# Slot-table construction cut into pieces, two gate/up banks for the last two tiles of the second pass, and the last tile's shared down projection moved behind the first slot's gate/up

A Trainium2 kernel in raw Bass, reviewed for correctness before it was run.

## The reference

~~~python
import numpy as np
import jax
import jax.numpy as jnp
def _softmax(x, axis=-1):
    return jax.nn.softmax(x, axis=axis)
def _gelu(x):
    return jax.nn.gelu(x, approximate=True)
def _silu(x):
    return jax.nn.silu(x)
def _sigmoid(x):
    return jax.nn.sigmoid(x)
def _layernorm(x, axis=-1, eps=1e-05):
    m = jnp.mean(x, axis=axis, keepdims=True)
    v = jnp.var(x, axis=axis, keepdims=True)
    return (x - m) / jnp.sqrt(v + eps)
def _scatter_add(tgt, idx, src, axis=0):
    return tgt.at[idx].add(src)
def _segment_sum(src, seg, n):
    return jax.ops.segment_sum(src, seg, n)
kernel_name = 'mk_macaron_d1_jaxref_r8_247ae2'
def setup_inputs(seed: int=0):
    np.random.seed(seed)
    _w = jnp.asarray
    def _L0_attn_setup():
        import jax, jax.numpy as jnp
        import numpy as np
        N_HEAD = 16
        def _phi(x):
            return jax.nn.silu(x) + 1.0
        key = jax.random.key(seed)
        ks = jax.random.split(key, 8)
        B, T, D = (8, 512, 128)
        s = 0.02
        return {'x': jax.random.normal(ks[0], (B, T, D), jnp.float32), 'Wq': jax.random.normal(ks[1], (D, D), jnp.float32) * s, 'bq': jax.random.normal(ks[2], (D,), jnp.float32) * s, 'Wk': jax.random.normal(ks[3], (D, D), jnp.float32) * s, 'Wv': jax.random.normal(ks[4], (D, D), jnp.float32) * s, 'bv': jax.random.normal(ks[5], (D,), jnp.float32) * s, 'Wo': jax.random.normal(ks[6], (D, D), jnp.float32) * s, 'bo': jax.random.normal(ks[7], (D,), jnp.float32) * s}
    _L0_attn_in = _L0_attn_setup()
    def _L0_ffn_setup():
        import jax, jax.numpy as jnp
        import numpy as np
        B, S, H = (2, 256, 128)
        E_ROUTED = 8
        TOP_K = 2
        I = 256
        key = jax.random.key(seed)
        ks = jax.random.split(key, 9)
        s = 0.02
        return {'x': jax.random.normal(ks[0], (B, S, H), dtype=jnp.float32), 'shared_gate': jax.random.normal(ks[1], (I, H), dtype=jnp.float32) * s, 'shared_up': jax.random.normal(ks[2], (I, H), dtype=jnp.float32) * s, 'shared_down': jax.random.normal(ks[3], (H, I), dtype=jnp.float32) * s, 'gate_w': jax.random.normal(ks[4], (E_ROUTED, H, I), dtype=jnp.float32) * s, 'up_w': jax.random.normal(ks[5], (E_ROUTED, H, I), dtype=jnp.float32) * s, 'down_w': jax.random.normal(ks[6], (E_ROUTED, I, H), dtype=jnp.float32) * s, 'router_w': jax.random.normal(ks[7], (E_ROUTED, H), dtype=jnp.float32) * s, 'routing_bias': jnp.zeros((E_ROUTED,), dtype=jnp.float32)}
    _L0_ffn_in = _L0_ffn_setup()
    _d = {'L0_attn_x': _L0_attn_in['x'], 'L0_attn_Wq': _L0_attn_in['Wq'], 'L0_attn_bq': _L0_attn_in['bq'], 'L0_attn_Wk': _L0_attn_in['Wk'], 'L0_attn_Wv': _L0_attn_in['Wv'], 'L0_attn_bv': _L0_attn_in['bv'], 'L0_attn_Wo': _L0_attn_in['Wo'], 'L0_attn_bo': _L0_attn_in['bo'], 'L0_ffn_shared_gate': _L0_ffn_in['shared_gate'], 'L0_ffn_shared_up': _L0_ffn_in['shared_up'], 'L0_ffn_shared_down': _L0_ffn_in['shared_down'], 'L0_ffn_gate_w': _L0_ffn_in['gate_w'], 'L0_ffn_up_w': _L0_ffn_in['up_w'], 'L0_ffn_down_w': _L0_ffn_in['down_w'], 'L0_ffn_router_w': _L0_ffn_in['router_w'], 'L0_ffn_routing_bias': _L0_ffn_in['routing_bias']}
    _x0 = _d['L0_attn_x']
    _d['L0_attn_x'] = jax.random.normal(jax.random.fold_in(jax.random.key(seed), 1), (32, 256, 128), dtype=_x0.dtype)
    del _x0
    return _d
def reference(L0_attn_x, L0_attn_Wq, L0_attn_bq, L0_attn_Wk, L0_attn_Wv, L0_attn_bv, L0_attn_Wo, L0_attn_bo, L0_ffn_shared_gate, L0_ffn_shared_up, L0_ffn_shared_down, L0_ffn_gate_w, L0_ffn_up_w, L0_ffn_down_w, L0_ffn_router_w, L0_ffn_routing_bias):
    def _L0_attn_ref(x, Wq, bq, Wk, Wv, bv, Wo, bo):
        import jax, jax.numpy as jnp
        import numpy as np
        N_HEAD = 16
        def _phi(x):
            return jax.nn.silu(x) + 1.0
        B, T, D = x.shape
        H = N_HEAD
        Dh = D // H
        scale = Dh ** (-0.25)
        q = x @ Wq.T + bq
        k = x @ Wk.T
        v = x @ Wv.T + bv
        q = q.reshape(B, T, H, Dh).transpose(0, 2, 1, 3) * scale
        k = k.reshape(B, T, H, Dh).transpose(0, 2, 1, 3) * scale
        v = v.reshape(B, T, H, Dh).transpose(0, 2, 1, 3)
        phi_q = _phi(q)
        phi_k = _phi(k)
        kv = jnp.einsum('bhtd,bhte->bhde', phi_k, v)
        out = jnp.einsum('bhtd,bhde->bhte', phi_q, kv)
        wv = out.transpose(0, 2, 1, 3).reshape(B, T, D)
        return wv @ Wo.T + bo
    def _L0_ffn_ref(x, shared_gate, shared_up, shared_down, gate_w, up_w, down_w, router_w, routing_bias):
        import jax, jax.numpy as jnp
        import numpy as np
        B, S, H = (2, 256, 128)
        E_ROUTED = 8
        TOP_K = 2
        I = 256
        b, s, h = x.shape
        shared = jnp.einsum('bsi,hi->bsh', jax.nn.silu(jnp.einsum('bsh,ih->bsi', x, shared_gate)) * jnp.einsum('bsh,ih->bsi', x, shared_up), shared_down)
        logits = jnp.einsum('bsh,eh->bse', x, router_w) + routing_bias
        probs = jax.nn.sigmoid(logits)
        scores, indices = jax.lax.top_k(probs, TOP_K)
        scores = scores / jnp.sum(scores, axis=-1, keepdims=True)
        t = b * s
        xf = x.reshape(t, h)
        idx = indices.reshape(t, TOP_K)
        sc = scores.reshape(t, TOP_K)
        w = jnp.zeros((t, E_ROUTED), dtype=x.dtype)
        w = w.at[jnp.arange(t)[:, None], idx].add(sc)
        g = jax.nn.silu(jnp.einsum('th,ehi->tei', xf, gate_w))
        u = jnp.einsum('th,ehi->tei', xf, up_w)
        combined = jnp.einsum('tei,eih,te->th', g * u, down_w, w)
        return shared + combined.reshape(b, s, h)
    x = L0_attn_x
    x = x + 0.5 * _L0_ffn_ref(_layernorm(x, axis=-1), L0_ffn_shared_gate, L0_ffn_shared_up, L0_ffn_shared_down, L0_ffn_gate_w, L0_ffn_up_w, L0_ffn_down_w, L0_ffn_router_w, L0_ffn_routing_bias)
    x = x + _L0_attn_ref(_layernorm(x, axis=-1), L0_attn_Wq, L0_attn_bq, L0_attn_Wk, L0_attn_Wv, L0_attn_bv, L0_attn_Wo, L0_attn_bo)
    x = x + 0.5 * _L0_ffn_ref(_layernorm(x, axis=-1), L0_ffn_shared_gate, L0_ffn_shared_up, L0_ffn_shared_down, L0_ffn_gate_w, L0_ffn_up_w, L0_ffn_down_w, L0_ffn_router_w, L0_ffn_routing_bias)
    return x
_drawn_inputs = setup_inputs
def setup_inputs(seed=0):
    import zlib
    import numpy as np
    out = dict(_drawn_inputs(seed))
    spreads = {'L0_ffn_routing_bias': (0.0, 0.8)}
    factors = {'L0_attn_bq': 22.833,
     'L0_attn_bo': 8.0,
     'L0_ffn_shared_gate': 8.0,
     'L0_ffn_shared_up': 8.0,
     'L0_ffn_shared_down': 8.0,
     'L0_ffn_gate_w': 8.0,
     'L0_ffn_up_w': 8.0,
     'L0_ffn_down_w': 8.0,
     'L0_ffn_router_w': 8.0}
    for name, (base, spread) in spreads.items():
        noise = np.random.default_rng([zlib.crc32(name.encode()), seed]).standard_normal(out[name].shape)
        drawn = base * np.exp(spread * noise) if base else spread * noise
        out[name] = jnp.asarray(drawn.astype(out[name].dtype))
    for name, factor in factors.items():
        out[name] = (out[name] * factor).astype(out[name].dtype)
    return out
~~~

## The kernel before

This version passed the check below.

Parts that the change does not touch are left out, as marked.

~~~python
from contextlib import ExitStack
import concourse.bass as bass
from concourse import mybir
F32 = mybir.dt.float32
F32R = mybir.dt.float32r
BF16 = mybir.dt.bfloat16
I32 = mybir.dt.int32
ALU = mybir.AluOpType
ACT = mybir.ActivationFunctionType
AX_X = mybir.AxisListType.X
P = 128
SUB = 4
TT = P * SUB
JS = 2
ROWS = P * JS
EXPERTS = 9
ROUTED = EXPERTS - 1
PICKS = 2
INNER = 256
HALVES = INNER // P
WIDE = 2 * INNER + HALVES * P
HEADS = 16
HEAD = P // HEADS
EPS = 1e-5
SCALE = float(HEAD) ** -0.25
Y_RING = 2
ROW_RING = 6
OUT_RING = 4
NUMBER, WEIGHT = P, P + 1
ROW = P + 2
SEND_RING = 6
XT_RING = 4
SEND_TO_RING = 4
TILES = 16
BATCHES = (((0,), (1,)) + tuple((t, t + 1) for t in range(2, TILES, 2)),
           tuple((t,) for t in range(TILES)))
MOST = max(len(b) for b in BATCHES[0]) * SUB
BATCH_OF = [[b for b, ts in enumerate(bs) for _ in ts] for bs in BATCHES]
FFN, ATTN = "ffn", "attention"
LAG_T, LAG_G = 1, 2
LEAVE = 8
LATE, LAST_GROUP = 10, 12
LATE_TURN = {10: -2, 11: -1, 12: 3, 13: 4, 14: 5, 15: 6}
TURNS = range(-2, TILES + LAG_G + 1)
def norm_calls():
    calls = [[(FFN, 0, t) for t in ts] for ts in ((0,), (1,), (2, 3), (4, 5, 6, 7), (8, 9, 10, 11), (12, 13, 14, 15))]
    calls += [[(ATTN, 1, t) for t in range(t0, t0 + 4)] for t0 in range(0, LAST_GROUP, 4)]
    for t in range(TILES):
        calls.append([(FFN, 1, t)])
        if t == LATE_TURN[TILES - 1]:
            calls.append([(ATTN, 1, a) for a in range(LAST_GROUP, TILES)])
    return calls
NORMS = norm_calls()
NORM_OF = {item: (q, i) for q, items in enumerate(NORMS) for i, item in enumerate(items)}
WIDEST = max(len(items) for items in NORMS) * SUB
TRANSPOSED = [(FFN, 0, t) for t in range(TILES)] + [
    item for i in TURNS for item in ((ATTN, 1, i + 2), (FFN, 1, i - LAG_T)) if 0 <= item[2] < TILES]
TR = {item: m for m, item in enumerate(TRANSPOSED)}
ROUTE_STEPS = 26
LOGITS_READ, MASK_STEP, SAFE_STEP, RECIP_STEP, RANKS_READ = 2, 14, 17, 18, 20
NORM_STEPS, POWER_STEPS = 10, 2
POWER_AFTER = 4
STEPS_OF = [POWER_STEPS if items[0][:2] == (FFN, 1) else NORM_STEPS for items in NORMS]
STEPS_BEFORE = [sum(STEPS_OF[:q]) for q in range(len(NORMS) + 1)]
CUBIC = 5.0 / 3.0
HALF_RSQRT_MAGIC = float(0x5F3759DF - 0x400000)
OUT_OF_RANGE = -1e30
PAD_BLOCKS = 2 * ROUTED - 1
ROUND = 1.5 * 2.0 ** 23
FIRST_SLOTS, COUNTED = 6, 4
FIRST_STEPS, PAIR_STEPS, TABLE_STEPS = 19, 21, 60
FULL_SLOTS, HALF_SLOTS = 65, 6
WARM_UP = 22
MIXED_AT = (7, 11, 17)
SLOTS = FULL_SLOTS + len(MIXED_AT)
MIXED_WEIGHTS_AFTER = (6, 8, 14)
FIRST_TABLE = 16
ROWS_TILE, RESULTS_TILE = 10, 12
def wait_count(eng, sem, value):
    if value > 0:
        eng.wait_ge(sem, value)
def macaron(nc, x_in, w_experts, router_wT, routing_bias, w_attn, bq, bv, bo, out):
    tokens = x_in.shape[0]
    tiles = TILES
    assert tokens == tiles * TT
    slots, entries = SLOTS, FULL_SLOTS + HALF_SLOTS
# ... lines 87 to 92 left out
    x_rows = nc.dram_tensor("x_rows", (ROUTED * region + (ROUTED - 1) * ROWS, ROW), F32, kind="Internal").ap()
    y_rows = nc.dram_tensor("y_rows", (nobody + PAD_BLOCKS * ROWS, P), F32, kind="Internal").ap()
    y_tiles = y_rows[0:nobody].rearrange("(n w p s) d -> n p w (s d)", w=PICKS, p=P, s=SUB)
    with ExitStack() as ctx:
        def sb(name, shape, dt=F32):
            return ctx.enter_context(nc.sbuf_tensor(name, shape, dt))
        def bank(name):
            return ctx.enter_context(nc.psum_tensor(name, [P, 512], F32))
        def sem(name):
            return ctx.enter_context(nc.semaphore(name))
# ... lines 103 to 233 left out
        shared_bank, rank_bank = y_bank
        proj_bank = [g_bank[1], u_bank[1]]
        kv_bank, kvo_bank = rank_bank[:, 0:2 * P], rank_bank[:, 2 * P:4 * P]
        att_bank = shared_bank
# ... lines 238 to 254 left out
        table_step, padded, nobody_region = sem("table_step"), sem("padded"), sem("nobody_region")
        gu_psum, silu_done, h_done = sem("gu_psum"), sem("silu_done"), sem("h_done")
        shared_psum, shared_added = sem("shared_psum"), sem("shared_added")
        rows_loaded, slot_gu_done = sems(ROW_RING, "rows_loaded"), sem("slot_gu_done")
# ... lines 259 to 266 left out
        proj_psum = sem("proj_psum")
        q_silu_done, k_silu_done, v_done = sem("q_silu_done"), sem("k_silu_done"), sem("v_done")
        phi_q_done, phi_k_done = sem("phi_q_done"), sem("phi_k_done")
        kv_psum, kv_done, kvo_psum, kvo_done = sem("kv_psum"), sem("kv_done"), sem("kvo_psum"), sem("kvo_done")
        att_psum, x_attended = sem("att_psum"), sem("x_attended")
        stored = sem("stored")
        SPLIT_ROUTER, SPLIT_ATTN = 1, EXPERTS + 2
# ... lines 274 to 288 left out
            return xT_hi[t % XT_RING], xT_lo[t % XT_RING]
        def norm_of(item, j):
            q, i = NORM_OF[item]
            k = i * SUB + j
            if item[0] == ATTN:
                k = item[2] * SUB + j
                return attn_shift[:, k:k + 1], attn_rstd[:, k:k + 1]
            return shift[q % 2][:, k:k + 1], rstd[q % 2][:, k:k + 1]
        def stats_ring(q):
            return 2 if NORMS[q][0] == (ATTN, 1, LAST_GROUP) else q % 2
        def normalised_after(item):
            return STEPS_BEFORE[NORM_OF[item][0] + 1]
        def batch_no(f, b):
            return f * len(BATCHES[0]) + b
        def slot_of(f, s):
            return f * slots + s
        def mixed(n):
            return n % slots in MIXED_AT
        def mixed_before(n):
            return sum(mixed(m) for m in range(n))
        def full_before(n):
            return n - mixed_before(n)
        def entry(s):
            return s - sum(m < s for m in MIXED_AT)
        def half_entries(s):
            first = FULL_SLOTS + 2 * MIXED_AT.index(s)
            return first, first + 1
        def place_of(e):
            return next(s for s in range(slots) if not mixed(s) and entry(s) == e)
        def rows_count(n):
            return sum(32 if mixed(m) else 16 for m in range(n % ROW_RING, n + 1, ROW_RING))
# ... lines 320 to 347 left out
        def _(sp):
# ... lines 349 to 368 left out
            def load_tables(f, first, last):
                sp.wait_ge(table_step, f * TABLE_STEPS + (FIRST_TABLE if first == 0 else TABLE_STEPS))
                for k, table in enumerate((row_table, w_table)):
                    sp.dma_start(table[0:1, first:last], slot_int[first:last, k:k + 1]).then_inc(tables_loaded, 16)
# ... lines 373 to 406 left out
            for f in range(2):
# ... lines 408 to 410 left out
                for s in range(FIRST_SLOTS):
                    load_rows(f, s)
                sp.wait_ge(table_step, f * TABLE_STEPS + FIRST_STEPS + 1)
                for e in range(ROUTED):
                    end = sp.value_load(pad_table[0:1, e:e + 1], min_val=e * region, max_val=(e + 1) * region - ROWS)
# ... lines 416 to 447 left out
        def _(pool):
# ... lines 449 to 481 left out
            def ffn_tile(f, t):
# ... lines 483 to 487 left out
                for w in range(PICKS):
                    for j in range(SUB):
                        k = i * SUB + j
                        pool.indirect_dma_start(
                            x_rows, bass.IndirectOffsetOnAxis(ap=send_to[b % SEND_TO_RING][:, w, k:k + 1], axis=0),
                            send[ring_of(f, t)][:, w, j, :], None).then_inc(sent[ring_of(f, t)], 16)
                        if f == 1 and w * SUB + j + 1 == POWER_AFTER and t + LAG_G < tiles:
                            deviation(t + LAG_G)
            def slot_tile(f, s):
                n = slot_of(f, s)
# ... lines 498 to 504 left out
            for f in range(2):
                if f == 1:
                    for t in range(LAG_G):
                        deviation(t)
                for t in range(tiles):
# ... lines 510 to 513 left out
        def _(act):
# ... lines 515 to 517 left out
            def high(item):
                kind, f, t = item
                act.wait_ge(xT_psum, TR[item] + 1)
                if kind == ATTN:
                    wait_count(act, proj_psum, 3 * (t - 1))
                elif f * tiles + t >= XT_RING:
                    act.wait_ge(gu_psum, 2 * (f * tiles + t - XT_RING) + 2)
                act.activation(xT_of(item)[0][:], tr_bank[:], ACT.Copy).then_inc(xT_hi_done, 1)
            def normalise(t):
                item = (ATTN, 1, t)
                act.wait_ge(norm_step, normalised_after(item))
                wait_count(act, xT_psum, TR[(ATTN, 1, t - 2)] + 1 if t > 1 else 0)
                for j in range(SUB):
                    bias, scale = norm_of(item, j)
                    last = act.activation(xn[t % 2][:, j, :], x_sub(t, j), ACT.Identity, bias=bias, scale=scale)
                last.then_inc(xn_done, 1)
            def silu(n, c):
                act.wait_ge(gu_psum, 2 * n + c + 1)
                wait_count(act, h_done, 2 * n + c - 1)
                act.activation(silu_g[c][:], g_bank[c if n < tiles else 0][:], ACT.Silu).then_inc(silu_done, 1)
            def send_normalised(f, t):
                item = (FFN, f, t)
                act.wait_ge(norm_step, normalised_after(item))
                wait_count(act, sent[ring_of(f, t)], sent_count(f, t - SEND_RING))
                if f == 1 and t == (RESULTS_TILE - tiles) % SEND_RING:
                    for m in range(slots - OUT_RING, slots):
                        act.wait_ge(y_sent[m % OUT_RING], y_sent_count(m))
                for j in range(SUB):
                    bias, scale = norm_of(item, j)
                    last = act.activation(send[ring_of(f, t)][:, 0, j, 0:P], x_sub(t, j), ACT.Identity, bias=bias,
                                          scale=scale)
                last.then_inc(send_xn_done, 1)
# ... lines 550 to 553 left out
            def route_silu(f, b):
                n = len(BATCHES[f][b]) * SUB
                act.wait_ge(route_step, batch_no(f, b) * ROUTE_STEPS + SAFE_STEP)
                act.activation(score_silu[:, :, 0:n], score_safe[:, :, 0:n], ACT.Silu).then_inc(score_silu_done, 1)
            def normalise_batch(f, b):
                for t in BATCHES[f][b]:
                    send_normalised(f, t)
                    send_second(f, t)
            def dispatch():
# ... lines 563 to 567 left out
                for b, ts in enumerate(BATCHES[f]):
                    ahead = BATCHES[f][b + 1] if b + 1 < len(BATCHES[f]) else ()
                    if ahead:
                        high((FFN, f, ahead[0]))
                    for c in range(HALVES):
                        silu(f * tiles + ts[0], c)
                    route_silu(f, b)
                    if len(ahead) > 1:
                        high((FFN, f, ahead[1]))
                    if len(ts) > 1:
                        for c in range(HALVES):
# ... lines 579 to 612 left out
            def slot_silu(f, s):
# ... lines 614 to 616 left out
                if s == 0:
                    act.wait_ge(h_done, 2 * (f + 1) * tiles)
                act.activation(silu_g[n % 2][:], g_bank[n % 2][:], ACT.Silu).then_inc(slot_silu_done, 1)
            def slot_stage(f):
                act.wait_ge(split_lo, split_expert(ROUTED))
# ... lines 622 to 630 left out
            def k_silu(t, h_):
# ... lines 632 to 634 left out
                act.activation(phi_k[t % 2][:, 2 * h_:2 * h_ + 2, :],
                               proj_bank[(3 * t + h_) % 2][:].rearrange("p (j n) -> p j n", j=2)[:, :, 0:P],
                               ACT.Silu, scale=SCALE).then_inc(k_silu_done, 1)
            def k_plus(t):
                act.wait_ge(k_silu_done, 2 * t + 2)
                k_all = phi_k[t % 2].rearrange("p s d -> p (s d)")
                act.activation(k_all, k_all, ACT.Identity, bias=ones[:, 0:1]).then_inc(phi_k_done, 1)
            def q_silu(t):
# ... lines 643 to 646 left out
                act.activation(phi_q[t % 2][:], proj_bank[(3 * t + 2) % 2][:], ACT.Silu, bias=bq_scaled[:, 0:1],
                               scale=SCALE).then_inc(q_silu_done, 1)
            def q_plus(t):
                act.wait_ge(q_silu_done, t + 1)
                act.activation(phi_q[t % 2][:], phi_q[t % 2][:], ACT.Identity, bias=ones[:, 0:1]).then_inc(phi_q_done, 1)
            def kvo_out(t):
# ... lines 653 to 655 left out
            def middle():
                normalise(0)
                normalise(1)
                for i in TURNS:
# ... lines 660 to 679 left out
                    if g:
                        silu(tiles + i - LAG_G, 1)
                    if 1 < i + 4 < tiles:
                        normalise(i + 4)
# ... lines 684 to 692 left out
        def _(pe):
# ... lines 694 to 712 left out
            def router(f, t):
                b = BATCH_OF[f][t]
                i = (t - BATCHES[f][b][0]) * SUB
                pe.wait_ge(xT_lo_done, TR[(FFN, f, t)] + 1)
                if i == 0 and batch_no(f, b) > 0:
                    pe.wait_ge(route_step, (batch_no(f, b) - 1) * ROUTE_STEPS + (RANKS_READ if f else LOGITS_READ))
                for j in range(SUB):
# ... lines 720 to 725 left out
            def ranks(f, b):
                n = len(BATCHES[f][b]) * SUB
                mask_ = mask[len(BATCHES[f][b])]
                pe.wait_ge(route_step, batch_no(f, b) * ROUTE_STEPS + MASK_STEP)
                out_ap = ranks_at[f][:, 0:(n + 1) * ROUTED]
                pe.matmul(out_ap, before[:], mask_[:].rearrange("p s e -> p (s e)"), start=True, stop=False)
                for j in range(n):
                    last = pe.matmul(out_ap[:, (j + 1) * ROUTED:].rearrange("p (s e) -> p s e", e=ROUTED), all_ones[:],
                                     mask_[:, j, :].unsqueeze(1).to_broadcast([P, n - j, ROUTED]),
                                     start=False, stop=(j == n - 1))
                last.then_inc(ranks_psum, 1)
            def gate_up(n, c, par):
                k = c if n < tiles else 0
                wait_count(pe, h_done, 2 * n + c - (1 if n < tiles else 0))
                w = w_gu[:, 0]
                xs = (xT_hi[par][:], xT_lo[par][:])
                g, u = slice(c * P, (c + 1) * P), slice(INNER + c * P, INNER + (c + 1) * P)
                three(g_bank[k][:], (w[:, 0, g], w[:, 1, g]), xs)
                three(u_bank[k][:], (w[:, 0, u], w[:, 1, u]), xs).then_inc(gu_psum, 1)
            def down_shared(f, t):
                n = f * tiles + t
                if n == 0:
                    pe.wait_ge(down_loaded, 16)
                pe.wait_ge(h_done, 2 * n + 2)
                wait_count(pe, shared_added, n)
                if f == 1:
                    pe.wait_ge(x_attended, min(t + LAG_G + 2, tiles))
                for j in range(SUB):
                    s = slice(j * P, (j + 1) * P)
# ... lines 755 to 761 left out
            def dispatch():
# ... lines 763 to 768 left out
                for b, ts in enumerate(BATCHES[f]):
                    ahead = BATCHES[f][b + 1] if b + 1 < len(BATCHES[f]) else ()
                    if ahead:
                        transpose_x((FFN, f, ahead[0]))
                    gate_up_tile(f, ts[0])
                    if b > 0:
                        down_shared(f, ts[0] - 1)
                    ranks(f, b)
                    if ahead:
                        router(f, ahead[0])
                    if len(ahead) > 1:
                        transpose_x((FFN, f, ahead[1]))
                    if len(ts) > 1:
                        gate_up_tile(f, ts[1])
                        down_shared(f, ts[0])
                    if len(ahead) > 1:
                        router(f, ahead[1])
            def slot_transpose(f, s):
                n = slot_of(f, s)
                pe.wait_ge(rows_loaded[n % ROW_RING], rows_count(n))
                wait_count(pe, slot_hi_done, n - 1)
                wait_count(pe, slot_lo_done, full_before(n - 1) if n > 1 else 0)
                for j in range(JS):
                    last = pe.transpose(slot_tr[n % 2][:, j * P:(j + 1) * P], rows[f][n % ROW_RING][:, j, 0:P], ident[:])
                last.then_inc(slot_xT_psum, 1)
            def slot_gate_up(f, s):
                n = slot_of(f, s)
                par = n % 2
                pe.wait_ge(slot_lo_done, full_before(n + 1))
                pe.wait_ge(slot_gu_done, full_before(n + 1))
                wait_count(pe, slot_h_done, n - 1)
                w = slot_gu[par]
                xs = (xT_hi[par][:, 0:ROWS], xT_lo[par][:, 0:ROWS])
                for bank_, base, signal in ((g_bank[par], 0, slot_g_psum), (u_bank[par], INNER, slot_u_psum)):
                    for c in range(HALVES):
                        i = slice(base + c * P, base + (c + 1) * P)
                        last = three(bank_[:, c * ROWS:(c + 1) * ROWS], (w[:, 0, i], w[:, 1, i]), xs)
                    last.then_inc(signal, 1)
            def mixed_gate_up(f, s):
                n = slot_of(f, s)
                par = n % 2
                q = f * len(MIXED_AT) + MIXED_AT.index(s)
                pe.wait_ge(slot_hi_done, n + 1)
                pe.wait_ge(mixed_w_loaded[q % 2], mixed_w_count(q))
                wait_count(pe, slot_h_done, n - 1)
                for bank_, base, signal in ((g_bank[par], 0, slot_g_psum), (u_bank[par], INNER, slot_u_psum)):
                    for c in range(HALVES):
                        for j in range(JS):
# ... lines 817 to 827 left out
                if s == 0:
                    pe.wait_ge(shared_added, (f + 1) * tiles)
                for j in range(JS):
                    for c in range(HALVES):
                        last = pe.matmul(y_bank[par][:, j * P:(j + 1) * P],
                                         h[par][0][:, c * ROWS + j * P:c * ROWS + (j + 1) * P],
                                         w_dn[:, bass.ds(e[j % len(e)], 1), c, :].rearrange("p e n -> p (e n)"),
                                         start=(c == 0), stop=(c == HALVES - 1))
                last.then_inc(slot_y_psum, 1)
            def slot_stage(f):
                pe.wait_ge(route_step, batch_no(f + 1, 0) * ROUTE_STEPS)
                slot_transpose(f, 0)
                down_shared(f, tiles - 1)
                for s in range(slots):
                    if s + 1 < slots:
                        slot_transpose(f, s + 1)
                    if mixed(s):
                        mixed_gate_up(f, s)
                    else:
                        slot_gate_up(f, s)
                    if s > 0:
                        slot_down(f, s - 1)
                slot_down(f, slots - 1)
            def project(t, h_):
                hi, lo = xT_of((ATTN, 1, t))
                if h_ == 0:
                    pe.wait_ge(xT_lo_done, TR[(ATTN, 1, t)] + 1)
                    wait_count(pe, v_done, 2 * t)
                else:
                    wait_count(pe, q_silu_done, t)
                for j in range(2):
                    s = slice((2 * h_ + j) * P, (2 * h_ + j + 1) * P)
                    last = three(proj_bank[(3 * t + h_) % 2][:, j * 2 * P:(j + 1) * 2 * P], (hi[:, s], lo[:, s]),
                                 (attn_hi[:, P:3 * P], attn_lo[:, P:3 * P]))
                last.then_inc(proj_psum, 1)
            def query(t):
                hi, lo = xT_of((ATTN, 1, t))
                pe.wait_ge(v_done, 2 * t + 1)
                three(proj_bank[(3 * t + 2) % 2][:], (attn_hi[:, 0:P], attn_lo[:, 0:P]), (hi[:], lo[:])).then_inc(proj_psum, 1)
            def key_value(t):
                pe.wait_ge(phi_k_done, t + 1)
                pe.wait_ge(v_done, 2 * t + 2)
                wait_count(pe, kvo_done, t)
                for b in range(2):
# ... lines 872 to 880 left out
            def attend(t):
                pe.wait_ge(kvo_done, t + 1)
                pe.wait_ge(phi_q_done, t + 1)
                wait_count(pe, x_attended, t)
                pe.wait_ge(shared_added, tiles + max(0, t - LAG_G - 1))
                if t == 0:
                    pe.wait_ge(bo_ready, 5)
# ... lines 888 to 893 left out
            def middle():
                for i in TURNS:
                    attn, proj, g, tr = 0 <= i < tiles, 0 <= i + 1 < tiles, 0 <= i - LAG_G < tiles, 0 <= i - LAG_T < tiles
                    if i == 0:
                        pe.wait_ge(y_out_done, slots)
# ... lines 899 to 904 left out
                    if g:
                        ranks(1, i - LAG_G)
                    if g:
                        gate_up(tiles + i - LAG_G, 0, (i - LAG_G) % XT_RING)
                    if attn:
                        times_wo(i)
# ... lines 911 to 932 left out
        def _(dve):
            stats_made = [0]
            stats_at = {}
            def norm_stats(item):
                kind, f, t = item
                q, i = NORM_OF[item]
                if kind == FFN and f == 0 and t in x_waits:
                    dve.wait_ge(*x_waits[t])
                if kind == FFN and f == 1:
# ... lines 942 to 999 left out
                                         in1=rstd[q % 2][:, 0:SUB], op0=ALU.mult, op1=ALU.mult).then_inc(norm_step, 1)
            def norm(q):
                for item in NORMS[q]:
                    norm_stats(item)
                normaliser(q, 0, NORM_STEPS)
            def low(item):
                hi, lo = xT_of(item)
                dve.wait_ge(xT_hi_done, TR[item] + 1)
                dve.tensor_tensor(lo[:], tr_bank[:], hi[:].bitcast(F32), ALU.subtract).then_inc(xT_lo_done, 1)
            def multiply(n, c):
                dve.wait_ge(silu_done, 2 * n + c + 1)
                wait_count(dve, shared_psum, n - 1)
                dve.tensor_tensor(h[n % 2][c][:], silu_g[c][:], u_bank[c if n < tiles else 0][:],
                                  ALU.mult).then_inc(h_done, 1)
            def add_shared(f, t):
                dve.wait_ge(shared_psum, f * tiles + t + 1)
                dve.scalar_tensor_tensor(out=x_tile(t), in0=shared_bank[:], scalar=0.5, in1=x_tile(t), op0=ALU.mult,
                                         op1=ALU.add).then_inc(shared_added, 1)
            def split_low(e):
                dve.wait_ge(split_hi, split_expert(e))
                dve.tensor_tensor(w_gu[:, e, 1, :], w_raw[e % 2][:], w_gu[:, e, 0, :].bitcast(F32),
                                  ALU.subtract).then_inc(split_lo, 1)
            def route(f, b, first, last):
                ts = BATCHES[f][b]
                n = len(ts) * SUB
# ... lines 1025 to 1134 left out
            def first_table(f, first, last):
# ... lines 1136 to 1139 left out
                for k in range(first, last):
                    if k == 0:
                        dve.wait_ge(route_step, batch_no(f, nb) * ROUTE_STEPS)
                    else:
                        dve.wait_ge(table_step, f * TABLE_STEPS + k)
                    if k == 0:
                        op = dve.scalar_tensor_tensor(out=by_cell(blocks[:, 0:width]), in0=filled[:, 0:nb + 1, :],
# ... lines 1147 to 1199 left out
                    op.then_inc(table_step, 1)
            def whole_table(f, first, last):
                nb = len(BATCHES[f])
                n_cells = nb * ROUTED
# ... lines 1204 to 1208 left out
                for k in range(first, last):
                    if k == 0:
                        dve.wait_ge(route_step, batch_no(f + 1, 0) * ROUTE_STEPS)
                    dve.wait_ge(table_step, f * TABLE_STEPS + FIRST_STEPS + k)
                    if k == 0:
                        op = dve.tensor_copy(pad_table[:], filled[0:1, nb, :])
# ... lines 1215 to 1308 left out
                    if k == 37:
                        op = dve.tensor_reduce(slot_sum[:], slot_value[:, :, 0:end + 1], AX_X, ALU.add)
                    if k == 38:
                        op = dve.scalar_tensor_tensor(out=slot_sum[:, 0:1], in0=place_in_list[:], scalar=float(ROWS),
                                                      in1=slot_sum[:, 0:1], op0=ALU.mult, op1=ALU.add)
                    if k == 39:
                        op = dve.scalar_tensor_tensor(out=slot_sum[:, 0:1], in0=second_rows[:], scalar=of_split[:, 0:1],
                                                      in1=slot_sum[:, 0:1], op0=ALU.mult, op1=ALU.add)
                    if k == 40:
                        dve.wait_ge(tables_loaded, tables_count(f, 0))
                        op = dve.tensor_copy(slot_int[:], slot_sum[:])
                    op.then_inc(table_step, 1)
            def add_pick(f, t, w):
                n = f * tiles + t
                if w == 0:
                    dve.wait_ge(y_loaded[t % Y_RING], (n // Y_RING + 1) * 16)
                else:
                    dve.wait_ge(first_added, n + 1)
                dve.tensor_tensor(x_tile(t), y_in[t % Y_RING][:, w, :], x_tile(t), ALU.add).then_inc((first_added, both_added)[w], 1)
            def multiply_tile(f, t):
                for c in range(HALVES):
                    multiply(f * tiles + t, c)
            def dispatch():
                f = 0
                norm(0)
# ... lines 1334 to 1336 left out
                for b, ts in enumerate(BATCHES[f]):
                    ahead = BATCHES[f][b + 1] if b + 1 < len(BATCHES[f]) else ()
                    route(f, b, 0, MASK_STEP)
                    if ahead:
                        low((FFN, f, ahead[0]))
                    multiply_tile(f, ts[0])
                    route(f, b, MASK_STEP, ROUTE_STEPS)
                    row_tails(f, b)
                    if ts[0] == COUNTED:
                        first_table(f, 0, FIRST_STEPS)
                        mixed_constants()
                    if not ahead:
                        whole_table(f, 0, 1)
                    if len(ahead) > 1:
                        low((FFN, f, ahead[1]))
                    if b + 2 < len(BATCHES[f]) and NORM_OF[(FFN, f, BATCHES[f][b + 2][0])][1] == 0:
                        norm(NORM_OF[(FFN, f, BATCHES[f][b + 2][0])][0])
                    if b > 0:
                        add_shared(f, ts[0] - 1)
                    if len(ts) > 1:
                        multiply_tile(f, ts[1])
                        add_shared(f, ts[0])
                    for t in ts:
                        if 1 <= t < EXPERTS:
                            split_low(t)
                        if t == tiles - 3:
                            dve.wait_ge(split_hi, SPLIT_ATTN)
                            dve.tensor_tensor(attn_lo[:], attn_raw[:, 0:3 * P], attn_hi[:].bitcast(F32),
                                              ALU.subtract).then_inc(split_lo, 1)
                            dve.wait_ge(bo_ready, 2)
                            dve.tensor_tensor(bo_lo[:], bo_rows[:], bo_hi[:].bitcast(F32), ALU.subtract).then_inc(bo_ready, 1)
                            dve.wait_ge(consts_ready, 1)
                            dve.tensor_scalar(bo_first[:], bo_hi[:].bitcast(F32), ident[0:2, 0:1], None, ALU.mult).then_inc(bo_ready, 1)
                            dve.wait_ge(bo_ready, 4)
                            dve.scalar_tensor_tensor(out=bo_parts[:], in0=bo_lo[:], scalar=ident[0:2, 1:2], in1=bo_first[:],
# ... lines 1372 to 1380 left out
            def slot_multiply(f, s):
# ... lines 1382 to 1385 left out
                wait_count(dve, slot_y_psum, n - 1)
                dve.tensor_tensor(h[par][0][:], silu_g[par][:], u_bank[par][:], ALU.mult).then_inc(slot_h_done, 1)
            def slot_results(f, s):
                n = slot_of(f, s)
                k, row = n % OUT_RING, rows[f][n % ROW_RING]
                dve.wait_ge(rows_loaded[n % ROW_RING], rows_count(n))
                wait_count(dve, y_sent[k], y_sent_count(n - OUT_RING))
                if s == 0:
                    dve.wait_ge(sent[ring_of(f, RESULTS_TILE)], sent_count(f, RESULTS_TILE))
                dve.tensor_copy(y_to[k][:], row[:, :, NUMBER]).then_inc(y_to_done, 1)
                dve.wait_ge(slot_y_psum, n + 1)
                dve.tensor_tensor(y_out[f][k][:], y_bank[n % 2][:, 0:ROWS].rearrange("p (j d) -> p j d", j=JS),
                                  row[:, :, WEIGHT:WEIGHT + 1].to_broadcast([P, JS, P]), ALU.mult).then_inc(y_out_done, 1)
            def slot_stage(f):
                slot_low(f, 0)
                add_shared(f, tiles - 1)
                for s in range(slots):
                    if s > 1:
                        slot_results(f, s - 2)
                    if s + 1 < slots:
                        slot_low(f, s + 1)
                    slot_multiply(f, s)
                    if s == 0:
                        whole_table(f, 1, PAIR_STEPS)
                    if s == 1:
                        whole_table(f, PAIR_STEPS, TABLE_STEPS - FIRST_STEPS)
                    for t in range(LATE if f == 0 else tiles):
                        if first_add(f, t) == s:
                            add_pick(f, t, 0)
                        if first_add(f, t) + 1 == s:
                            add_pick(f, t, 1)
                            if f == 0:
                                norm_stats((ATTN, 1, t))
                        q, i = NORM_OF[(ATTN, 1, t)]
                        if f == 0 and i == len(NORMS[q]) - 1:
                            if first_add(f, t) + 2 == s:
                                normaliser(q, 0, NORM_STEPS // 2)
                            if first_add(f, t) + 3 == s:
# ... lines 1424 to 1426 left out
            def value(t, h_):
# ... lines 1428 to 1430 left out
                dve.tensor_tensor(v_sb[t % 2][:, 2 * h_:2 * h_ + 2, :],
                                  proj_bank[(3 * t + h_) % 2][:].rearrange("p (j n) -> p j n", j=2)[:, :, P:2 * P],
                                  bv_b[:].unsqueeze(1).to_broadcast([P, 2, P]), ALU.add).then_inc(v_done, 1)
            def mask_heads(t):
                dve.wait_ge(kv_psum, t + 1)
# ... lines 1436 to 1466 left out
            def middle():
                for i in TURNS:
                    attn, proj, g, tr = 0 <= i < tiles, 0 <= i + 1 < tiles, 0 <= i - LAG_G < tiles, 0 <= i - LAG_T < tiles
                    late = [t for t in LATE_TURN if LATE_TURN[t] == i]
                    if attn:
                        mask_heads(i)
                    if i + 2 < tiles:
                        low((ATTN, 1, i + 2))
                    if proj:
                        value(i + 1, 0)
                    for t in late:
                        add_pick(0, t, 0)
                    if g:
                        route(1, i - LAG_G, RECIP_STEP, ROUTE_STEPS)
                        row_tails(1, i - LAG_G)
                        if i - LAG_G == tiles - 1:
                            whole_table(1, 0, 1)
                        multiply(tiles + i - LAG_G, 0)
                    if tr:
                        low((FFN, 1, i - LAG_T))
                    if proj:
                        value(i + 1, 1)
                    for t in late:
                        add_pick(0, t, 1)
                        norm_stats((ATTN, 1, t))
                    step = 2 * (i - COUNTED - LAG_G)
                    if 0 <= step < FIRST_STEPS:
                        first_table(1, step, min(step + 2, FIRST_STEPS))
                    if attn:
                        add_attention(i)
                        norm_stats((FFN, 1, i))
                        variance(i)
                    if tr:
                        route(1, i - LAG_T, 0, MASK_STEP)
                    if attn:
                        shift_rows(i)
                    for t in late:
                        if t in (LAST_GROUP - 1, tiles - 1):
                            normaliser(NORM_OF[(ATTN, 1, t)][0], 0, NORM_STEPS)
                    if g:
                        multiply(tiles + i - LAG_G, 1)
                    if tr:
                        route(1, i - LAG_T, MASK_STEP, RECIP_STEP)
                    if 0 <= i - LAG_G - 1 < tiles - 1:
                        add_shared(1, i - LAG_G - 1)
            dispatch()
            slot_stage(0)
            dve.wait_ge(consts_ready, 3)
            middle()
            slot_stage(1)
            for t in range(tiles):
                for w in range(PICKS):
                    if first_add(1, t) + w >= slots:
                        add_pick(1, t, w)
_OUT = ((32, 256, 128), "float32")
def kernel(**inputs):
    import numpy as np
    import concourse.bacc as bacc
# ... lines 1525 to 1541 left out
    args = [nc.dram_tensor(k, v.shape, mybir.dt.from_np(v.dtype), kind="ExternalInput").ap() for k, v in arrays.items()]
    out = nc.dram_tensor("out", (a["L0_attn_x"].size // P, P), F32, kind="ExternalOutput").ap()
# ... lines 1544 to 1547 left out
~~~

## The change

The change shortens the hand-over from the dispatch of tiles to the slot stage in both FFN passes. The whole-table steps 1 to 40 on the vector engine are cut into pieces by `TABLE_PIECES` and placed where that engine would wait. Tiles 30 and 31 use two gate/up bank pairs again, because the attention projections no longer need `g_bank[1]` and `u_bank[1]`. The tensor engine starts the first slot's transposes and gate/up before `down_shared(f, tiles - 1)`, and `add_shared` for that tile follows the first slot's multiply.

~~~diff
--- before.py
+++ after.py
@@ -67,9 +67,11 @@
 OUT_OF_RANGE = -1e30
 PAD_BLOCKS = 2 * ROUTED - 1
 ROUND = 1.5 * 2.0 ** 23
 FIRST_SLOTS, COUNTED = 6, 4
-FIRST_STEPS, PAIR_STEPS, TABLE_STEPS = 19, 21, 60
+FIRST_STEPS, TABLE_STEPS = 19, 60
+TABLE_PIECES = {"last tile": (1, 8), "dispatched": (8, 15), 0: (15, 22), 1: (22, 28), 2: (28, 33), 3: (33, 37), 4: (37, 41)}
+TWO_BANKS_FROM = 2 * TILES - 2
 FULL_SLOTS, HALF_SLOTS = 65, 6
 WARM_UP = 22
 MIXED_AT = (7, 11, 17)
 SLOTS = FULL_SLOTS + len(MIXED_AT)
@@ -297,8 +299,10 @@
         def stats_ring(q):
             return 2 if NORMS[q][0] == (ATTN, 1, LAST_GROUP) else q % 2
         def normalised_after(item):
             return STEPS_BEFORE[NORM_OF[item][0] + 1]
+        def gate_bank(n, c):
+            return c if n < tiles or n >= TWO_BANKS_FROM else 0
         def batch_no(f, b):
             return f * len(BATCHES[0]) + b
         def slot_of(f, s):
             return f * slots + s
@@ -533,9 +537,9 @@
                 last.then_inc(xn_done, 1)
             def silu(n, c):
                 act.wait_ge(gu_psum, 2 * n + c + 1)
                 wait_count(act, h_done, 2 * n + c - 1)
-                act.activation(silu_g[c][:], g_bank[c if n < tiles else 0][:], ACT.Silu).then_inc(silu_done, 1)
+                act.activation(silu_g[c][:], g_bank[gate_bank(n, c)][:], ACT.Silu).then_inc(silu_done, 1)
             def send_normalised(f, t):
                 item = (FFN, f, t)
                 act.wait_ge(norm_step, normalised_after(item))
                 wait_count(act, sent[ring_of(f, t)], sent_count(f, t - SEND_RING))
@@ -734,10 +738,13 @@
                                      mask_[:, j, :].unsqueeze(1).to_broadcast([P, n - j, ROUTED]),
                                      start=False, stop=(j == n - 1))
                 last.then_inc(ranks_psum, 1)
             def gate_up(n, c, par):
-                k = c if n < tiles else 0
-                wait_count(pe, h_done, 2 * n + c - (1 if n < tiles else 0))
+                k = gate_bank(n, c)
+                wait_count(pe, h_done, 2 * n + c - (1 if n < tiles or n > TWO_BANKS_FROM else 0))
+                if n >= TWO_BANKS_FROM and k == 1:
+                    pe.wait_ge(q_silu_done, tiles)
+                    pe.wait_ge(v_done, 2 * tiles)
                 w = w_gu[:, 0]
                 xs = (xT_hi[par][:], xT_lo[par][:])
                 g, u = slice(c * P, (c + 1) * P), slice(INNER + c * P, INNER + (c + 1) * P)
                 three(g_bank[k][:], (w[:, 0, g], w[:, 1, g]), xs)
@@ -796,8 +803,10 @@
                 par = n % 2
                 pe.wait_ge(slot_lo_done, full_before(n + 1))
                 pe.wait_ge(slot_gu_done, full_before(n + 1))
                 wait_count(pe, slot_h_done, n - 1)
+                if s == 0:
+                    pe.wait_ge(h_done, 2 * (f + 1) * tiles - 1)
                 w = slot_gu[par]
                 xs = (xT_hi[par][:, 0:ROWS], xT_lo[par][:, 0:ROWS])
                 for bank_, base, signal in ((g_bank[par], 0, slot_g_psum), (u_bank[par], INNER, slot_u_psum)):
                     for c in range(HALVES):
@@ -836,16 +845,17 @@
                 last.then_inc(slot_y_psum, 1)
             def slot_stage(f):
                 pe.wait_ge(route_step, batch_no(f + 1, 0) * ROUTE_STEPS)
                 slot_transpose(f, 0)
-                down_shared(f, tiles - 1)
                 for s in range(slots):
                     if s + 1 < slots:
                         slot_transpose(f, s + 1)
                     if mixed(s):
                         mixed_gate_up(f, s)
                     else:
                         slot_gate_up(f, s)
+                    if s == 0:
+                        down_shared(f, tiles - 1)
                     if s > 0:
                         slot_down(f, s - 1)
                 slot_down(f, slots - 1)
             def project(t, h_):
@@ -1008,9 +1018,9 @@
                 dve.tensor_tensor(lo[:], tr_bank[:], hi[:].bitcast(F32), ALU.subtract).then_inc(xT_lo_done, 1)
             def multiply(n, c):
                 dve.wait_ge(silu_done, 2 * n + c + 1)
                 wait_count(dve, shared_psum, n - 1)
-                dve.tensor_tensor(h[n % 2][c][:], silu_g[c][:], u_bank[c if n < tiles else 0][:],
+                dve.tensor_tensor(h[n % 2][c][:], silu_g[c][:], u_bank[gate_bank(n, c)][:],
                                   ALU.mult).then_inc(h_done, 1)
             def add_shared(f, t):
                 dve.wait_ge(shared_psum, f * tiles + t + 1)
                 dve.scalar_tensor_tensor(out=x_tile(t), in0=shared_bank[:], scalar=0.5, in1=x_tile(t), op0=ALU.mult,
@@ -1317,8 +1327,10 @@
                     if k == 40:
                         dve.wait_ge(tables_loaded, tables_count(f, 0))
                         op = dve.tensor_copy(slot_int[:], slot_sum[:])
                     op.then_inc(table_step, 1)
+            def table_piece(f, k):
+                whole_table(f, *TABLE_PIECES[k])
             def add_pick(f, t, w):
                 n = f * tiles + t
                 if w == 0:
                     dve.wait_ge(y_loaded[t % Y_RING], (n // Y_RING + 1) * 16)
@@ -1355,8 +1367,11 @@
                         add_shared(f, ts[0] - 1)
                     if len(ts) > 1:
                         multiply_tile(f, ts[1])
                         add_shared(f, ts[0])
+                    if not ahead:
+                        table_piece(f, "last tile")
+                        table_piece(f, "dispatched")
                     for t in ts:
                         if 1 <= t < EXPERTS:
                             split_low(t)
                         if t == tiles - 3:
@@ -1397,19 +1412,20 @@
                 dve.tensor_tensor(y_out[f][k][:], y_bank[n % 2][:, 0:ROWS].rearrange("p (j d) -> p j d", j=JS),
                                   row[:, :, WEIGHT:WEIGHT + 1].to_broadcast([P, JS, P]), ALU.mult).then_inc(y_out_done, 1)
             def slot_stage(f):
                 slot_low(f, 0)
-                add_shared(f, tiles - 1)
                 for s in range(slots):
                     if s > 1:
                         slot_results(f, s - 2)
                     if s + 1 < slots:
                         slot_low(f, s + 1)
+                    if s == 0:
+                        table_piece(f, s)
                     slot_multiply(f, s)
                     if s == 0:
-                        whole_table(f, 1, PAIR_STEPS)
-                    if s == 1:
-                        whole_table(f, PAIR_STEPS, TABLE_STEPS - FIRST_STEPS)
+                        add_shared(f, tiles - 1)
+                    elif s in TABLE_PIECES:
+                        table_piece(f, s)
                     for t in range(LATE if f == 0 else tiles):
                         if first_add(f, t) == s:
                             add_pick(f, t, 0)
                         if first_add(f, t) + 1 == s:
@@ -1481,8 +1497,10 @@
                         row_tails(1, i - LAG_G)
                         if i - LAG_G == tiles - 1:
                             whole_table(1, 0, 1)
                         multiply(tiles + i - LAG_G, 0)
+                        if i - LAG_G == tiles - 1:
+                            table_piece(1, "last tile")
                     if tr:
                         low((FFN, 1, i - LAG_T))
                     if proj:
                         value(i + 1, 1)
@@ -1508,8 +1526,10 @@
                     if tr:
                         route(1, i - LAG_T, MASK_STEP, RECIP_STEP)
                     if 0 <= i - LAG_G - 1 < tiles - 1:
                         add_shared(1, i - LAG_G - 1)
+                    if g and i - LAG_G == tiles - 1:
+                        table_piece(1, "dispatched")
             dispatch()
             slot_stage(0)
             dve.wait_ge(consts_ready, 3)
             middle()
~~~

## The check

The check is the build for the chip, then a run in the instruction-level simulator with its race detector on. The run must end, and the outputs must be finite and agree with the reference within bounds. The ways it can end:

A. it passes
B. a data race: two accesses to the same memory (SBUF, PSUM or DRAM) that nothing orders, a PSUM bank conflict among them
C. a semaphore race: a wait that different increments can meet, or an increment or clear that is not ordered with a wait and can change what the wait sees
D. deadlock or hang: instructions wait on each other for ever, whether the build finds the cycle, the simulator stops, or the run times out
E. NaN or inf turns up in an output or on the way
F. wrong values: finite, but they differ from the reference by more than the check allows
G. a read of memory that was never written or still holds another tile's data, or an access out of bounds
H. the build refuses the kernel: no space, an operand or instruction that the hardware rules do not allow, or a check of the builder such as low-precision accumulation
I. the chip stops the program with an error

## The review, before the run

**Gate/up banks, n = 30 and 31.** `gate_up(30, 0)` waits `h_done` 60, so bank 0 is free of tile 29. `gate_up(30, 1)` writes the old projection banks after `q_silu_done` 16 and `v_done` 32. Those are the same signals that `project` and `query` use for reuse, taken at their final counts. `gate_up(31, 0)` waits 61 and `gate_up(31, 1)` waits 62, the multiplies that last read banks 0 and 1. `silu`, `multiply` and `gate_up` all use `gate_bank`. Safe.

**First slot against the last tile.** `slot_gate_up(f, 0)` writes bank 0 after `h_done` 31 or 63, which is `multiply(·, 0)` of the last tile. `slot_gate_up(f, 1)` follows `down_shared(f, 15)`, which waits 32 or 64. Safe.

**`h` tiles.** `slot_multiply(f, 0)` writes `h[0][0]`, last read by `down_shared(f, 14)`. `add_shared(f, 14)` already waited for that. `slot_multiply(f, 1)` writes `h[1][0]`, read by `down_shared(f, 15)`. `add_shared(f, tiles - 1)` at s = 0 orders it. Safe.

**`shared_bank`.** `slot_down(f, 0)` still waits `shared_added` (f+1)·16, and that add precedes anything that depends on `slot_down`. No cycle.

**Table steps.** The ranges 0–1, 1–8, 8–15, 15–22, 22–28, 28–33, 33–37 and 37–41 are contiguous and end at 41 = 60 − 19. The last piece runs at s = 4, before `slot_low` of slot 6 needs the full table. No deadlock. Scratch reuse inside the unseen steps is a small risk.

**`xT` ring.** Slots 0 and 1 take ring entries 0 and 1, whose gate/up reads ended with tiles 12 and 13. ACT and DVE have both seen later signals. Safe.

**Slot transpose banks, second pass: least trust.** Seven full banks are visible: `tr_bank`, two g, two u, two y. Router logits must take the eighth. In the second pass `kv_bank` and `kvo_bank` fill `rank_bank`, so `ranks_at[1]` must lie in the logits bank. The router's wait `RANKS_READ if f else LOGITS_READ` agrees. `slot_transpose` does not wait for the readers of slot n−1, so the two `slot_tr` entries should be separate banks. Only `tr_bank` and the logits bank are left for them.

One of `slot_transpose(1, 0)` and `slot_transpose(1, 1)` therefore overwrites the bank from which DVE reads the ranks of tile 15. That read lies in `route(1, 15, RECIP_STEP, ROUTE_STEPS)`, turn 17, and ends at step 20. It is complete at `route_step` (9+15)·26+20 = 644.

The apparent guard is `pe.wait_ge(route_step, batch_no(f + 1, 0) * ROUTE_STEPS)`. `batch_no(2, 0)` is 2·9 = 18, so the wait is for 468. The second pass has 16 batches, not 9, and the full count is 25·26 = 650.

Before the change, `gate_up(31, 1)` waited `h_done` 63. That is `multiply(31, 0)`, which DVE runs after the route steps, so the short wait did no harm. The new wait is 62, `multiply(30, 1)` from turn 16. `ranks(1, 15)` proves only step 14. `down_shared(1, 14)` needs `h_done` 62 and `shared_added` 30, both from turn 16.

The transposes' `slot_hi_done` and `slot_lo_done` counts were reached in the first pass. `rows_loaded` for the first six slots comes from the early first table. The new `h_done` 63 wait sits in `slot_gate_up`, after both transposes. `down_shared(1, 15)`, which waits 64 and used to precede `slot_transpose(1, 1)`, now follows it.

Nothing visible orders the PE write after the DVE read. In time the read probably comes first, since twelve or more 512-column matmuls stand between, so the values would probably be right. A detector that goes by ordering should still report it. The Trainium skill's PSUM page also makes a TensorE write and a VectorE read of one bank and quadrant a collision even at disjoint columns.

**Numerics.** Operands and formulas are unchanged.

Chances: A 27%, B 58%, C 3%, D 3%, E 1%, F 3%, G 2%, H 3%, I 0%.

Forecast: B

## The result

The version failed with a data race.

~~~text
PsumBankConflict: PSUM bank conflict (core 0): PE WRITE(route_bank) and the earlier DVE READ(route_bank) both use PSUM bank 7, partitions 0-31, and nothing orders them: the earlier instruction is DVE instruction #1525 and engine PE is only synchronized with DVE instructions through #1523. Two engines may not access one 2048-byte PSUM bank within the same 32-partition quadrant at the same time, reads included and whether or not their bytes overlap (here partitions 0-127 on DVE and 0-127 on PE): the bank is one single-ported RAM per partition and the hardware does not arbitrate. On trn2 the NEFF runs to completion and NRT reports TRAINIUM_NC_ERROR_TYPE_PSUM_COLLISION (NRT_EXEC_COMPLETED_WITH_ERR, code 1004), a colliding read can return corrupted data and a colliding Activation or DVE write is mostly dropped; measured for every pairing of a PE write, an Activation read or write and a DVE read or write in one block, clean across quadrants and across banks. Order the two with a semaphore wait, or put them on different banks. (neuron-cc's scheduler fences such pairs, in a pass concourse does not run; Tile serializes the accesses to each PSUM bank.)
Prior Instruction I-21062 : DVE TensorTensor wait:S[route_step]>=643 out=[dt.float32@filled_set+128:[[136, 128], [1, 8]]] in=[dt.float32@filled_set+120:[[136, 128], [1, 8]], dt.float32@route_bank_set+160:[[512, 128], [1, 8]]] op=AluOpType.add  update:S[route_step]++1
Current Instruction I-14366 :  PE Matmult wait:S[slot_lo_done]>=65 out=[dt.float32@route_bank_set:[[512, 128], [1, 128]]] in=[dt.float32@ident_set:[[128, 128], [1, 128]], dt.float32@send2_set+780:[[1040, 128], [1, 128]]] start_tensor_calc=True stop_tensor_calc=True is_transpose=True tile_size=(128, 128) tile_position=(0, 0) 
~~~

## The repair

A later version passed the same check. Against the failing version:

~~~diff
--- before.py
+++ after.py
@@ -298,18 +298,20 @@
             return shift[q % 2][:, k:k + 1], rstd[q % 2][:, k:k + 1]
         def stats_ring(q):
             return 2 if NORMS[q][0] == (ATTN, 1, LAST_GROUP) else q % 2
         def normalised_after(item):
             return STEPS_BEFORE[NORM_OF[item][0] + 1]
         def gate_bank(n, c):
             return c if n < tiles or n >= TWO_BANKS_FROM else 0
         def batch_no(f, b):
             return f * len(BATCHES[0]) + b
+        def routed(f):
+            return (batch_no(f, len(BATCHES[f]) - 1) + 1) * ROUTE_STEPS
         def slot_of(f, s):
             return f * slots + s
         def mixed(n):
             return n % slots in MIXED_AT
         def mixed_before(n):
             return sum(mixed(m) for m in range(n))
         def full_before(n):
             return n - mixed_before(n)
         def entry(s):
@@ -838,19 +840,19 @@
                     pe.wait_ge(shared_added, (f + 1) * tiles)
                 for j in range(JS):
                     for c in range(HALVES):
                         last = pe.matmul(y_bank[par][:, j * P:(j + 1) * P],
                                          h[par][0][:, c * ROWS + j * P:c * ROWS + (j + 1) * P],
                                          w_dn[:, bass.ds(e[j % len(e)], 1), c, :].rearrange("p e n -> p (e n)"),
                                          start=(c == 0), stop=(c == HALVES - 1))
                 last.then_inc(slot_y_psum, 1)
             def slot_stage(f):
-                pe.wait_ge(route_step, batch_no(f + 1, 0) * ROUTE_STEPS)
+                pe.wait_ge(route_step, routed(f))
                 slot_transpose(f, 0)
                 for s in range(slots):
                     if s + 1 < slots:
                         slot_transpose(f, s + 1)
                     if mixed(s):
                         mixed_gate_up(f, s)
                     else:
                         slot_gate_up(f, s)
                     if s == 0:
@@ -1212,19 +1214,19 @@
                 nb = len(BATCHES[f])
                 n_cells = nb * ROUTED
                 width = n_cells + ROUTED
                 more = width + ROUTED
                 singles = n_cells + ROUTED
                 end = singles + ROUTED
                 totals = blocks[:, n_cells:width]
                 for k in range(first, last):
                     if k == 0:
-                        dve.wait_ge(route_step, batch_no(f + 1, 0) * ROUTE_STEPS)
+                        dve.wait_ge(route_step, routed(f))
                     dve.wait_ge(table_step, f * TABLE_STEPS + FIRST_STEPS + k)
                     if k == 0:
                         op = dve.tensor_copy(pad_table[:], filled[0:1, nb, :])
                     if k == 1:
                         op = dve.scalar_tensor_tensor(out=by_cell(blocks[:, 0:width]), in0=filled[:, 0:nb + 1, :],
                                                       scalar=0.5 * (ROWS - 1),
                                                       in1=region_start.unsqueeze(1).to_broadcast([P, nb + 1, ROUTED]),
                                                       op0=ALU.add, op1=ALU.subtract)
                     if k == 2:
~~~

## Which parts matter

Each of these was run through the same check:

- only the part of the repair at lines 307 to 307 (from `def slot_of(f, s):`) of the failing version: failed with a data race, as before
- the repair without its part at lines 847 to 847 (from `pe.wait_ge(route_step, batch_no(f + 1, 0) * ROUTE_STEPS)`) of the failing version: failed with a data race, as before
- the repair without its part at lines 1221 to 1221 (from `dve.wait_ge(route_step, batch_no(f + 1, 0) * ROUTE_STEPS)`) of the failing version: passed the check

## Why

**The two instructions.** The DVE read waits for `route_step` 643. With `ROUTE_STEPS` 26, batch 15 of the second pass has `batch_no(1, 15)` = 9 + 15 = 24, and 24·26 = 624. So the read is step 19 of that batch, and it raises `route_step` to 644. It adds eight rank columns at `route_bank` offset 160 to row 15 of `filled` and writes row 16. It runs in DVE's turn 17, in `route(1, i - LAG_G, RECIP_STEP, ROUTE_STEPS)`.

The PE write is a transpose that waits for `slot_lo_done` 65. `slot_transpose` waits for `full_before(n - 1)`. `slots` is 65 + 3 = 68 and `full_before(68)` = 68 − 3 = 65, so n = 69. That is `slot_transpose(1, 1)`, and output columns 0 to 127 make it j = 0. The second slot's transpose buffer therefore shares bank 7 with the ranks.

**The missing order.** The guard at the head of PE's `slot_stage` is `pe.wait_ge(route_step, batch_no(f + 1, 0) * ROUTE_STEPS)`. `batch_no` multiplies f by the first pass's nine batches. For f = 0 it gives 9·26 = 234, which is right. For f = 1 it gives 18·26 = 468, but the second pass has 16 batches and ends at 25·26 = 650. The wait for 468 is met long before 644.

The line is older than the change. Two other waits had covered the second slot:

- `gate_up(31, 1)` waited for `h_done` 2·31 + 1 = 63. That is `multiply(31, 0)`, which DVE issues after the route steps of turn 17. The change makes the wait 62, which is `multiply(30, 1)` of turn 16.
- `down_shared(f, tiles - 1)` stood between `slot_transpose(f, 0)` and `slot_transpose(f, 1)` and waited for `h_done` 64. The change puts it after `slot_gate_up(f, 0)`, behind both transposes.

The new `h_done` 63 wait sits in `slot_gate_up`, also after both transposes. The newest DVE work PE has seen is then `add_shared(1, 13)`, through `shared_added` 30 in `down_shared(1, 14)`. This fits the message: if each step is one DVE instruction, that add is #1523, step 18 is #1524 and the read is #1525.

**The repair.** `routed(f)` computes the end from the pass's own last batch: 234 for f = 0 and 650 for f = 1. PE's wait at 847 then covers 644, so the transpose cannot start before the read has finished. This is a real semaphore order, so it cures the fault and does not merely silence the check.

The runs decide the parts. The helper alone still fails, the repair without line 847 still fails, and the repair without line 1221 passes. So the PE wait is the cure and the helper only supplies its value. The DVE wait in `whole_table` has the same wrong count but no part in this race. The likely reason that it does no harm there is that DVE issues step 0 of the table after the route steps; the route step in the message waits on its predecessor's increment, and if the steps after it do the same, the read has finished by then (their code is not printed).

**Not settled.** By the arithmetic, either displaced wait kept in place would have covered this transpose (not run). The simulator calls the DVE read the earlier of the two, so the run does not show a wrong value.

## On a chip

It can do harm: the PSUM page of the Trainium skill says that a TensorE write and a VectorE read of one bank and quadrant at the same time raise `PSUM_COLLISION` (status 1004) and can corrupt the read, even at disjoint columns. By the code, the j = 1 half of the same transpose writes columns 128 to 255, so if PE ran far enough ahead it would also overwrite the ranks at column 160. Whether the two meet in time on a chip is not shown.

## The review in hindsight

The review named the fault and chose the right letter. The deciding step was to evaluate the guard for f = 1: "`batch_no(2, 0)` is 2·9 = 18, so the wait is for 468", set against 644 for the read and 650 for the pass. It then followed the waits that had hidden the short count, "Before the change, `gate_up(31, 1)` waited `h_done` 63", and the moved `down_shared(1, 15)`, and found neither left in front of the second transpose.

The shared bank was inferred by counting banks. The review left open which of the two transposes hits it; the message's count of 65 shows the second slot. It did not mention that DVE's `whole_table` carries the same wrong count; the runs show that line is not needed for the check.

## What to carry to other kernels

When a wait is lowered or a wait-carrying call is moved, list everything that later code on that engine had been getting from it, because a neighbouring guard may have been wrong all along and covered by it. Evaluate every semaphore count for each pass with its real number of batches: a formula built on the first pass's count can be right for pass 0 and far too low for pass 1. Check PSUM order by bank and quadrant, not by column.
